# A change to a kernel

A Trainium2 kernel in raw Bass for eight cores. Each change is traced through the code before it is run; then its result is given, and at the end why.

## The inputs

The reference program's inputs, by name, type and shape, before any split over the cores:

~~~text
dense_ctx: float32 [2048, 16]
ids: int32 [2048, 32]
tbl_0: float32 [12500, 256]
tbl_1: float32 [1000, 256]
tbl_2: float32 [1250, 256]
tbl_3: float32 [12500, 256]
tbl_4: float32 [1250, 256]
tbl_5: float32 [1250, 256]
tbl_6: float32 [1000, 256]
tbl_7: float32 [12500, 256]
tbl_8: float32 [12500, 256]
tbl_9: float32 [1250, 256]
tbl_10: float32 [1250, 256]
tbl_11: float32 [1250, 256]
tbl_12: float32 [1250, 256]
tbl_13: float32 [1250, 256]
tbl_14: float32 [1250, 256]
tbl_15: float32 [1250, 256]
tbl_16: float32 [1250, 256]
tbl_17: float32 [12500, 256]
tbl_18: float32 [1000, 256]
tbl_19: float32 [1250, 256]
tbl_20: float32 [12500, 256]
tbl_21: float32 [12500, 256]
tbl_22: float32 [1250, 256]
tbl_23: float32 [1000, 256]
tbl_24: float32 [1000, 256]
tbl_25: float32 [1000, 256]
tbl_26: float32 [1250, 256]
tbl_27: float32 [1250, 256]
tbl_28: float32 [1000, 256]
tbl_29: float32 [1250, 256]
tbl_30: float32 [1250, 256]
tbl_31: float32 [1000, 256]
W_top1: float32 [512, 512]
b_top1: float32 [512]
W_top2: float32 [512, 256]
b_top2: float32 [256]
W_top3: float32 [256, 1]
~~~

## The kernel

This version passes the check below.

~~~python
from contextlib import ExitStack
import concourse.bass as bass
from concourse import mybir
P = 128
F32 = mybir.dt.float32
I32 = mybir.dt.int32
U32 = mybir.dt.uint32
ALU = mybir.AluOpType
ACT = mybir.ActivationFunctionType
CORES = 8
N_FEAT = 32
DEPTH = 256
HALVES = DEPTH // P
N_DENSE = 16
TILES = 2
ROWS = TILES * P
F = N_FEAT
GATHERS = ROWS * F // P
UNITS = GATHERS // 2
UNIT = 2 * P
LAST_UNIT = UNITS - 1
assert UNITS * UNIT == ROWS * F
X_RING = 24
QUAD = P // N_FEAT
Q = P // QUAD
QUADS = TILES * Q
GROUP = 4
BANK_QUADS = 2048 // (4 * N_FEAT)
GROUPS = QUADS // GROUP
TILE_GROUPS = Q // GROUP
K_TILES = 4
B = 8
BLOCKS = ((8, 0), (16, 0), (24, 0), (24, 16))
SQUARES = (8, 24)
EARLY_BLOCKS, LATE_BLOCKS = (1, 2), (0, 3)
T_COLUMNS = (slice(16, 24), slice(24, 32), slice(0, 16))
T_PIECES = len(T_COLUMNS)
WARM_FIRST, WARM_LAST = 28, 8
def quads_until(step):
    return UNIT * max(0, min(step, UNITS)) // F // QUAD
def groups_until(step):
    return quads_until(step) // GROUP
FIRST_DONE = next(step for step in range(UNITS) if quads_until(step) >= Q)
STAGES = (None, None, "turn", "layer1a", "layer1b", "layer2", "layer3")
FIRST_TILE_AT = {FIRST_DONE + k: what for k, what in enumerate(STAGES)}
LAYER1_PARTS = {"layer1a": (0, 1), "layer1b": (2, 3)}
def by_dve(u):
    if FIRST_DONE < u <= FIRST_DONE + 2:
        return False
    return u % 2 == 0 and u != LAST_UNIT
def copied_by_dve(u):
    return sum(by_dve(v) or v == LAST_UNIT for v in range(u))
def copied_by_act(u):
    return sum(not by_dve(v) for v in range(u))
def unit_spans(u):
    spans, at = [], 0
    while at < UNIT:
        row, slot = divmod(UNIT * u + at, F)
        left = UNIT - at
        if slot or left < F:
            piece = (at, row, 1, slot, min(F - slot, left))
        else:
            piece = (at, row, left // F, 0, F)
        spans.append(piece)
        at += piece[2] * piece[4]
    return spans
def row_places():
    return [(q // Q, Q * j + q % Q) for q in range(QUADS) for j in range(QUAD)]
def operand_rows():
    def row(a, b):
        i, m = sorted((a, b))
        return i * (2 * N_FEAT - i - 1) // 2 + (m - i - 1)
    n_pairs = N_FEAT * (N_FEAT - 1) // 2
    rows = []
    for m0, i0 in BLOCKS:
        for m in range(m0, m0 + B):
            for i in range(i0, i0 + 2 * B):
                if m == i:
                    rows.append(n_pairs + B * SQUARES.index(m0) + m - m0)
                elif m0 <= i < m:
                    rows.append(row(i - B, m - B))
                else:
                    rows.append(row(i, m))
    assert sorted(rows) == list(range(n_pairs + N_DENSE))
    return rows
def build(nc, ids, joined, dense, w1, b1, w2, b2, w3, y):
    H1, H2 = w1.shape[2], w2.shape[2]
    M1, M2 = H1 // P, H2 // P
    with ExitStack() as ctx:
        def sb(name, shape, dt=F32):
            return ctx.enter_context(nc.sbuf_tensor(name, shape, dt))
        def ps(name, shape):
            return ctx.enter_context(nc.psum_tensor(name, shape, F32))
        def sem(name):
            return ctx.enter_context(nc.semaphore(name))
        ids_sb = sb("ids_sb", [P, 2, GATHERS], I32)
        rows_sb = sb("rows_sb", [P, GATHERS], U32)
        X = sb("X", [P, X_RING, DEPTH])
        XT = sb("XT", [P, HALVES, ROWS, N_FEAT])
        Z = sb("Z", [P, N_FEAT, Q])
        T = sb("T", [P, 2, N_FEAT, N_FEAT // 2])
        TT = sb("TT", [P, K_TILES, P])
        h1 = sb("h1", [P, M1, P])
        h2 = sb("h2", [P, M2, P])
        y_sb = sb("y_sb", [1, TILES, P])
        dense_sb = sb("dense_sb", [P, TILES, N_DENSE])
        w1_sb = sb("w1_sb", [P, K_TILES, H1])
        w2_sb = sb("w2_sb", [P, M1, H2])
        w3_sb = sb("w3_sb", [P, M2])
        b1_sb = sb("b1_sb", [P, M1])
        b2_sb = sb("b2_sb", [P, M2])
        ident = sb("ident", [P, P])
        below = sb("below", [P, B, B])
        xt_ps = [ps(f"xt_ps{k}", [P, HALVES, UNIT]) for k in range(2)]
        dots_ps = [ps(f"dots_ps{k}", [P, BANK_QUADS, N_FEAT]) for k in range(2)]
        def turned_rows(u, h):
            return xt_ps[h][:, 0, :] if u == LAST_UNIT else xt_ps[u % 2][:, h, :]
        banks = [ps(f"bank{k}", [P, 4, P]) for k in range(4)]
        turn_banks = [banks[0:3], [xt_ps[0][:, :, :].rearrange("p h (k b) -> p (h k) b", b=P),
                                   dots_ps[0][:, :, :].rearrange("p (k q) m -> p k (q m)", k=4),
                                   xt_ps[1][:, :, :].rearrange("p h (k b) -> p (h k) b", b=P)]]
        TURNED_AT = {EARLY_BLOCKS[0]: (0, 0), EARLY_BLOCKS[1]: (1, 0), LATE_BLOCKS[0]: (2, 0), LATE_BLOCKS[1]: (2, 1)}
        H2_BANK = (0, 1)
        Y_BANK = 2
        WARM_BANK = 3
        ids_landed = sem("ids_landed")
        dense_landed = sem("dense_landed")
        w1_landed = sem("w1_landed")
        w2_landed = sem("w2_landed")
        small_landed = sem("small_landed")
        gathered = [sem(f"gathered{g}") for g in range(GATHERS)]
        slots_waited = sem("slots_waited")
        rows_ready = sem("rows_ready")
        ident_zeroed = sem("ident_zeroed")
        ident_ready = sem("ident_ready")
        below_ready = sem("below_ready")
        turned = sem("turned")
        xt_by_dve = sem("xt_by_dve")
        xt_by_act = sem("xt_by_act")
        dots_done = sem("dots_done")
        z_by_dve = sem("z_by_dve")
        z_by_act = sem("z_by_act")
        z_turned = sem("z_turned")
        squares_set = sem("squares_set")
        t_ready = sem("t_ready")
        c_turned = sem("c_turned")
        tt_by_dve = sem("tt_by_dve")
        tt_by_act = sem("tt_by_act")
        h1_summed = sem("h1_summed")
        h1_by_act = sem("h1_by_act")
        h1_by_dve = sem("h1_by_dve")
        h2_summed = sem("h2_summed")
        h2_by_act = sem("h2_by_act")
        h2_by_dve = sem("h2_by_dve")
        y_summed = sem("y_summed")
        y_ready = sem("y_ready")
        y_stored = sem("y_stored")
        block = ctx.enter_context(nc.Block())
        @block.sync
        def _(sp):
            sp.dma_start(ids_sb[:, :, :], ids).then_inc(ids_landed, 16)
            sp.dma_start(dense_sb[:, :, :], dense).then_inc(dense_landed, 16)
            sp.dma_start(w1_sb[:, :, :], w1).then_inc(w1_landed, 16)
            sp.dma_start(w2_sb[:, :, :], w2).then_inc(w2_landed, 16)
            sp.dma_start(b1_sb[:, :], b1).then_inc(small_landed, 16)
            sp.dma_start(b2_sb[:, :], b2).then_inc(small_landed, 16)
            sp.dma_start(w3_sb[:, :], w3).then_inc(small_landed, 16)
            sp.wait_ge(y_ready, TILES)
            sp.dma_start(y, y_sb[:, :, :].rearrange("o t b -> o (t b)")).then_inc(y_stored, 16)
            sp.wait_ge(y_stored, 16)
        @block.gpsimd
        def _(pool):
            pool.memset(ident[:, :], 0.0).then_inc(ident_zeroed, 1)
            pool.wait_ge(ident_zeroed, 1)
            pool.affine_select(out=ident[:, :], in_=ident[:, :], compare_op=ALU.not_equal, fill=1.0,
                               base=0, pattern=[[-1, P]], channel_multiplier=1).then_inc(ident_ready, 1)
            pool.memset(below[:, :, :], 1.0).then_inc(below_ready, 1)
            pool.wait_ge(below_ready, 1)
            pool.affine_select(out=below[:, :, :], in_=below[:, :, :], compare_op=ALU.is_gt, fill=0.0, base=0,
                               pattern=[[1, B], [-1, B]], channel_multiplier=0).then_inc(below_ready, 1)
            pool.wait_ge(rows_ready, 1)
            for g in range(GATHERS):
                if g >= X_RING and g % 2 == 0:
                    pool.wait_ge(turned, (g - X_RING) // 2 + 1)
                    pool.sem_inc(slots_waited, 1)
                pool.indirect_dma_start(
                    X[:, g % X_RING, :], None, joined, bass.IndirectOffsetOnAxis(rows_sb[:, g:g + 1], 0)
                ).then_inc(gathered[g], 16)
        @block.tensor
        def _(pe):
            def wait_copied(u):
                if copied_by_dve(u):
                    pe.wait_ge(xt_by_dve, copied_by_dve(u))
                if copied_by_act(u):
                    pe.wait_ge(xt_by_act, copied_by_act(u))
            def turn_unit(u):
                if u >= 2:
                    wait_copied(u if u == LAST_UNIT else u - 1)
                for e in range(2):
                    g = 2 * u + e
                    pe.wait_ge(gathered[g], 16)
                    for h in range(HALVES):
                        last = pe.transpose(turned_rows(u, h)[:, e * P:(e + 1) * P], X[:, g % X_RING, h * P:(h + 1) * P],
                                            ident[:, :])
                last.then_inc(turned, 1)
            def keep_warm(turns):
                for _ in range(turns):
                    pe.transpose(banks[WARM_BANK][:, 0, :], ident[:, :], ident[:, :])
            def dots(first, end):
                for q in range(first, end):
                    g, place = divmod(q, GROUP)
                    if g >= 2 and place == 0:
                        pe.wait_ge((z_by_dve, z_by_act)[g % 2], g // 2)
                    for h in range(HALVES):
                        for j in range(QUAD):
                            rows = XT[:, h, QUAD * q + j, :]
                            last = pe.matmul(dots_ps[g % 2][Q * j:Q * (j + 1), place, :], rows, rows,
                                             start=(h == 0), stop=(h == HALVES - 1))
                    if place == GROUP - 1:
                        last.then_inc(dots_done, 1)
            def turn_c(t, blocks):
                if t > 0:
                    pe.wait_ge(y_ready, t)
                for k in blocks:
                    bank, place = TURNED_AT[k]
                    m0, i0 = BLOCKS[k]
                    if k in EARLY_BLOCKS:
                        pe.wait_ge(z_turned, T_PIECES * t + EARLY_BLOCKS.index(k) + 1)
                    else:
                        pe.wait_ge(t_ready, t + 1)
                    pe.transpose(turn_banks[t][bank][:, place, :], T[:, i0 // (2 * B), m0:m0 + B, :].rearrange("p m i -> p (m i)"),
                                 ident[:, :]).then_inc(c_turned, 1)
            def layer1(t, m, blocks):
                for k in blocks:
                    if k in EARLY_BLOCKS:
                        pe.wait_ge(tt_by_act, len(EARLY_BLOCKS) * t + EARLY_BLOCKS.index(k) + 1)
                    else:
                        pe.wait_ge(tt_by_dve, t + 1)
                    last = pe.matmul(banks[m][:, m, :], w1_sb[:, k, m * P:(m + 1) * P], TT[:, k, :],
                                     start=(k == EARLY_BLOCKS[0]), stop=(k == LATE_BLOCKS[-1]))
                if LATE_BLOCKS[-1] in blocks:
                    last.then_inc(h1_summed, 1)
            def layer2(t):
                for k in range(M1):
                    if k == 0:
                        pe.wait_ge(h1_by_dve, M1 // 2 * t + 1)
                    pe.wait_ge((h1_by_act, h1_by_dve)[k % 2], M1 // 2 * t + k // 2 + 1)
                    for m in range(M2):
                        last = pe.matmul(banks[H2_BANK[m]][:, m, :], w2_sb[:, k, m * P:(m + 1) * P], h1[:, k, :],
                                         start=(k == 0), stop=(k == M1 - 1))
                        if k == M1 - 1:
                            last.then_inc(h2_summed, 1)
            def layer3(t):
                for k in range(M2):
                    pe.wait_ge((h2_by_act, h2_by_dve)[k], t + 1)
                    last = pe.matmul(banks[Y_BANK][0:1, 3, :], w3_sb[:, k:k + 1], h2[:, k, :],
                                     start=(k == 0), stop=(k == M2 - 1))
                last.then_inc(y_summed, 1)
            pe.wait_ge(ident_ready, 1)
            keep_warm(WARM_FIRST)
            for step in range(UNITS):
                turn_unit(step)
                if quads_until(step) > quads_until(step - 1):
                    wait_copied(step)
                    dots(quads_until(step - 1), quads_until(step))
                what = FIRST_TILE_AT.get(step)
                if what == "turn":
                    turn_c(0, EARLY_BLOCKS + LATE_BLOCKS)
                if what == "layer1a":
                    pe.wait_ge(w1_landed, 16)
                    pe.wait_ge(w2_landed, 16)
                    pe.wait_ge(small_landed, 48)
                for m in LAYER1_PARTS.get(what, ()):
                    layer1(0, m, EARLY_BLOCKS + LATE_BLOCKS)
                if what == "layer2":
                    layer2(0)
                if what == "layer3":
                    layer3(0)
            wait_copied(UNITS)
            dots(quads_until(UNITS - 1), QUADS)
            keep_warm(WARM_LAST)
            turn_c(TILES - 1, EARLY_BLOCKS)
            for k in EARLY_BLOCKS:
                for m in range(M1):
                    layer1(TILES - 1, m, (k,))
                    if k == EARLY_BLOCKS[1] and m == 0:
                        turn_c(TILES - 1, LATE_BLOCKS)
            for m in range(M1):
                layer1(TILES - 1, m, LATE_BLOCKS)
            layer2(TILES - 1)
            layer3(TILES - 1)
        def copy_turned(engine_copy, u):
            for at, row, rows, slot, slots in unit_spans(u):
                done = engine_copy(XT[:, :, row:row + rows, slot:slot + slots],
                                   xt_ps[u % 2][:, :, at:at + rows * slots].rearrange("p h (b f) -> p h b f", f=slots))
            return done
        def copy_last_turned(engine_copy, h):
            for at, row, rows, slot, slots in unit_spans(LAST_UNIT):
                done = engine_copy(XT[:, h, row:row + rows, slot:slot + slots],
                                   turned_rows(LAST_UNIT, h)[:, at:at + rows * slots].rearrange("p (b f) -> p b f", f=slots))
            return done
        def copy_dots(engine_copy, g):
            first = GROUP * g % Q
            return engine_copy(Z[:, :, first:first + GROUP].rearrange("p m q -> p q m"), dots_ps[g % 2][:, 0:GROUP, :])
        @block.vector
        def _(dve):
            def group_dots(g):
                dve.wait_ge(dots_done, g + 1)
                copy_dots(dve.tensor_copy, g).then_inc(z_by_dve, 1)
            def turn_z(t):
                dve.wait_ge(z_by_dve, TILE_GROUPS // 2 * (t + 1))
                dve.wait_ge(z_by_act, TILE_GROUPS // 2 * (t + 1))
                if t > 0:
                    dve.wait_ge(c_turned, K_TILES * t)
                for columns in T_COLUMNS:
                    dve.transpose(T[:, :, columns, :].rearrange("p c m i -> p m c i"), Z[:, columns, :]).then_inc(z_turned, 1)
                if t == 0:
                    dve.wait_ge(below_ready, 2)
                    dve.wait_ge(dense_landed, 16)
                dve.wait_ge(z_turned, T_PIECES * (t + 1))
                def square(m):
                    return T[:, m // (2 * B), m:m + B, m % (2 * B):m % (2 * B) + B]
                for m in SQUARES:
                    done = dve.copy_predicated(square(m), below[:, :, :].bitcast(U32), square(m - B))
                done.then_inc(squares_set, 1)
                dve.wait_ge(squares_set, t + 1)
                for s, m in enumerate(SQUARES):
                    half = T[:, m // (2 * B), :, :].rearrange("p m i -> p (m i)")
                    at = m * 2 * B + m % (2 * B)
                    diagonal = half[:, at:at + (B - 1) * (2 * B + 1) + 1:2 * B + 1]
                    done = dve.tensor_copy(diagonal, dense_sb[:, t, B * s:B * s + B])
                done.then_inc(t_ready, 1)
            def operand(t):
                dve.wait_ge(c_turned, K_TILES * (t + 1))
                dve.tensor_copy(TT[:, 0:K_TILES:3, :], turn_banks[t][2][:, 0:2, :]).then_inc(tt_by_dve, 1)
            def relu1(t, m):
                dve.wait_ge(h1_summed, M1 * t + m + 1)
                dve.tensor_scalar(h1[:, m, :], banks[m][:, m, :], b1_sb[:, m:m + 1], 0.0,
                                  ALU.add, ALU.max).then_inc(h1_by_dve, 1)
            def relu2(t):
                m = 1
                dve.wait_ge(h2_summed, M2 * t + m + 1)
                dve.tensor_scalar(h2[:, m, :], banks[H2_BANK[m]][:, m, :], b2_sb[:, m:m + 1], 0.0,
                                  ALU.add, ALU.max).then_inc(h2_by_dve, 1)
            dve.wait_ge(ids_landed, 16)
            dve.tensor_tensor(rows_sb[:, :], ids_sb[:, 0, :], ids_sb[:, 1, :], ALU.add).then_inc(rows_ready, 1)
            for step in range(UNITS):
                if by_dve(step):
                    dve.wait_ge(turned, step + 1)
                    copy_turned(dve.tensor_copy, step).then_inc(xt_by_dve, 1)
                if step == LAST_UNIT:
                    dve.wait_ge(turned, step + 1)
                    copy_last_turned(dve.tensor_copy, 0).then_inc(xt_by_dve, 1)
                for g in range(groups_until(step - 1), groups_until(step)):
                    if g % 2 == 0:
                        group_dots(g)
                    if g == TILE_GROUPS - 1:
                        turn_z(0)
                what = FIRST_TILE_AT.get(step)
                if what == "turn":
                    operand(0)
                if what == "layer1a":
                    dve.wait_ge(small_landed, 48)
                for m in LAYER1_PARTS.get(what, ()):
                    if m % 2 == 1:
                        relu1(0, m)
                if what == "layer2":
                    relu2(0)
            for g in range(groups_until(UNITS - 1), GROUPS):
                if g % 2 == 0:
                    group_dots(g)
            turn_z(TILES - 1)
            operand(TILES - 1)
            for m in range(1, M1, 2):
                relu1(TILES - 1, m)
            relu2(TILES - 1)
        @block.scalar
        def _(act):
            def copy(dst, src):
                return act.activation(dst, src, ACT.Copy)
            def group_dots(g):
                act.wait_ge(dots_done, g + 1)
                if g == TILE_GROUPS + 1:
                    act.wait_ge(z_turned, T_PIECES)
                copy_dots(copy, g).then_inc(z_by_act, 1)
            def operand(t):
                for e, k in enumerate(EARLY_BLOCKS):
                    act.wait_ge(c_turned, K_TILES * t + e + 1)
                    copy(TT[:, k, :], turn_banks[t][e][:, 0, :]).then_inc(tt_by_act, 1)
            def relu1(t, m):
                act.wait_ge(h1_summed, M1 * t + m + 1)
                act.activation(h1[:, m, :], banks[m][:, m, :], ACT.Relu,
                               bias=b1_sb[:, m:m + 1]).then_inc(h1_by_act, 1)
            def relu2(t):
                m = 0
                act.wait_ge(h2_summed, M2 * t + m + 1)
                act.activation(h2[:, m, :], banks[H2_BANK[m]][:, m, :], ACT.Relu,
                               bias=b2_sb[:, m:m + 1]).then_inc(h2_by_act, 1)
            def out(t):
                act.wait_ge(y_summed, t + 1)
                copy(y_sb[:, t, :], banks[Y_BANK][0:1, 3, :]).then_inc(y_ready, 1)
            for step in range(UNITS):
                if step == LAST_UNIT:
                    act.wait_ge(turned, step + 1)
                    copy_last_turned(copy, 1).then_inc(xt_by_act, 1)
                elif not by_dve(step):
                    act.wait_ge(turned, step + 1)
                    copy_turned(copy, step).then_inc(xt_by_act, 1)
                for g in range(groups_until(step - 1), groups_until(step)):
                    if g % 2 == 1:
                        group_dots(g)
                what = FIRST_TILE_AT.get(step)
                if what == "turn":
                    operand(0)
                if what == "layer1a":
                    act.wait_ge(small_landed, 48)
                for m in LAYER1_PARTS.get(what, ()):
                    if m % 2 == 0:
                        relu1(0, m)
                if what == "layer2":
                    relu2(0)
                if what == "layer3":
                    out(0)
            for g in range(groups_until(UNITS - 1), GROUPS):
                if g % 2 == 1:
                    group_dots(g)
            operand(TILES - 1)
            for m in range(0, M1, 2):
                relu1(TILES - 1, m)
            relu2(TILES - 1)
            out(TILES - 1)
def kernel(**inputs):
    import numpy as np
    import concourse.bacc as bacc
    from concourse.bass_utils import run_bass_kernel_spmd
    nc = bacc.Bacc("TRN2", target_bir_lowering=False, num_devices=1)
    per_core = [{} for _ in range(CORES)]
    def given(name, parts):
        parts = [np.ascontiguousarray(a) for a in parts]
        for arrays, a in zip(per_core, parts):
            arrays[name] = a
        return nc.dram_tensor(name, parts[0].shape, mybir.dt.from_np(parts[0].dtype), kind="ExternalInput").ap()
    def same(name, a):
        return given(name, [np.ascontiguousarray(a)] * CORES)
    joined = [np.asarray(inputs[f"tbl_{f}"]) for f in range(N_FEAT)]
    before = np.cumsum([0] + [t.shape[0] for t in joined[:-1]]).astype(np.int32)
    def pairs(a):
        return a.reshape(GATHERS, P).T
    ids_in = np.asarray(inputs["ids"])
    assert ids_in.shape[0] == CORES * ROWS
    ids = ids_in.reshape(CORES, ROWS, F)
    before = pairs(np.broadcast_to(before, (ROWS, F)))
    ids = given("ids", [np.stack([pairs(ids[c]), before], axis=1) for c in range(CORES)])
    joined = same("joined", np.concatenate(joined, axis=0))
    tile, lane = np.array(row_places()).T
    dense_in = np.asarray(inputs["dense_ctx"]).reshape(CORES, ROWS, N_DENSE)
    dense = np.empty((CORES, P, TILES, N_DENSE), dense_in.dtype)
    dense[:, lane, tile] = dense_in
    dense = given("dense_ctx", list(dense))
    def by_partition(w):
        return w.reshape(-1, P, w.shape[1]).transpose(1, 0, 2)
    w1 = same("w1", by_partition(np.asarray(inputs["W_top1"])[operand_rows()]))
    b1 = same("b1", np.asarray(inputs["b_top1"]).reshape(-1, P).T)
    w2 = same("w2", by_partition(np.asarray(inputs["W_top2"])))
    b2 = same("b2", np.asarray(inputs["b_top2"]).reshape(-1, P).T)
    w3 = same("w3", np.asarray(inputs["W_top3"]).reshape(-1, P).T)
    y = nc.dram_tensor("y", (1, ROWS), F32, kind="ExternalOutput").ap()
    build(nc, ids, joined, dense, w1, b1, w2, b2, w3, y)
    result = run_bass_kernel_spmd(nc, per_core, core_ids=list(range(CORES)))
    y = np.stack([r["y"][0] for r in result.results])
    return y[:, tile * P + lane].reshape(-1, 1)
~~~

## The check

Each version is built for the chip and then run in the instruction-level simulator with its race detector on. The run must end, and the outputs must be finite and agree with the reference within bounds. A version can fail by a data race, a semaphore race, a deadlock, NaN or inf, wrong values, a read of memory that it has not written, or a refusal by the build. The simulator fills memory that was never written with NaN and refuses most reads of bytes that still belong to an earlier tile.

## Change 1, to the kernel above

~~~diff
--- before.py
+++ after.py
@@ -36,6 +36,7 @@
 T_COLUMNS = (slice(16, 24), slice(24, 32), slice(0, 16))
 T_PIECES = len(T_COLUMNS)
 WARM_FIRST, WARM_LAST = 28, 8
+WARM_COPYING, WARM_GATHERING = 6, 5
 def quads_until(step):
     return UNIT * max(0, min(step, UNITS)) // F // QUAD
 def groups_until(step):
@@ -256,13 +257,18 @@
                     last = pe.matmul(banks[Y_BANK][0:1, 3, :], w3_sb[:, k:k + 1], h2[:, k, :],
                                      start=(k == 0), stop=(k == M2 - 1))
                 last.then_inc(y_summed, 1)
+            def what_follows(step):
+                return step != LAST_UNIT and step not in FIRST_TILE_AT
             pe.wait_ge(ident_ready, 1)
             keep_warm(WARM_FIRST)
             for step in range(UNITS):
                 turn_unit(step)
+                keep_warm(WARM_COPYING)
                 if quads_until(step) > quads_until(step - 1):
                     wait_copied(step)
                     dots(quads_until(step - 1), quads_until(step))
+                if what_follows(step):
+                    keep_warm(WARM_GATHERING)
                 what = FIRST_TILE_AT.get(step)
                 if what == "turn":
                     turn_c(0, EARLY_BLOCKS + LATE_BLOCKS)
~~~

### Trace

1. Hunks in order.
 - Hunk 1 adds the constants `WARM_COPYING, WARM_GATHERING = 6, 5`.
 - Hunk 2 adds `what_follows(step)`, false at `LAST_UNIT` and at keys of `FIRST_TILE_AT`.
 - It also adds `keep_warm(WARM_COPYING)` after `turn_unit(step)` on every step, and `keep_warm(WARM_GATHERING)` after the dots where `what_follows` holds.
 - Both calls write `banks[3][:, 0, :]` from `ident`. No semaphore, tensor or shape is added.

2. Numbers. `GATHERS` = 256·32/128 = 64, `UNITS` = 32, `LAST_UNIT` = 31. `quads_until(s)` = 2s and `Q` = 32, so `FIRST_DONE` = 16. The keys are 16, 17 (None), 18 turn, 19 layer1a, 20 layer1b, 21 layer2, 22 layer3. The gathering warmups run at steps 0–15 and 23–30; the copying warmups run at 0–31.

3. Operand legality. The warm transpose is the one already used by `keep_warm(WARM_FIRST)`: fp32 128×128 from SBUF into 512 bytes of one PSUM bank. `ident` is complete before it, closed by `pe.wait_ge(ident_ready, 1)`. The output is read by nobody, so its values cannot reach `y`.

4. Can the added transposes disturb a semaphore? They carry no `then_inc`. In `turn_unit` the increment stays on `last`, the last data transpose, and `dots` puts its own on its last matmul. Every wait keeps its count, and no new wait exists, so no cycle is added.

5. Who else uses bank 3? `turn_banks[0]` is `banks[0:3]`, `H2_BANK` is 0 and 1, and `Y_BANK` is 2. `layer1` writes `banks[m][:, m, :]` with m = 3 at step 20, since `LAYER1_PARTS["layer1b"]` is (2, 3). The reader is the vector engine: `relu1(0, 3)` reads `banks[3][:, 3, :]`. Columns 0–127 and 384–511 are disjoint bytes of the same 2 KiB bank, over the same four quadrants.

6. Does a warm transpose break an accumulation? It may clear the bank's written-bits, but `layer1(0, 3, EARLY_BLOCKS + LATE_BLOCKS)` opens and closes its four-matmul group with no warmup inside. In the tail no `keep_warm` follows `turn_c(TILES - 1, EARLY_BLOCKS)`. Values stay right.

7. First trips. At steps 0 and 1 `turn_unit` has no copy wait; six warm transposes follow, then five more. No other engine touches bank 3 yet. At step 20 the six warmups precede `layer1(0, 3)` on the same queue, and nothing has read bank 3 before, so that step is clean.

8. Step 21: is the warmup ordered after `relu1(0, 3)`? TensorE runs `layer1(0, 3)` at step 20, incrementing `h1_summed` to 4, which releases the vector engine's read. TensorE then enters `turn_unit(21)`, which calls `wait_copied(20)`.
 - `copied_by_dve(20)` counts units 0, 2, …, 16 (18 goes to scalar) = 9.
 - `copied_by_act(20)` = 11, units up to 19.
 - The vector engine's program at step 20 is: copy unit 20 (`xt_by_dve` = 10), no even group (g = 9 is odd), then `relu1(0, 3)`.
 
 The wait for 9 therefore says nothing about that read.

9. Other orderings before the warmup: `gathered[42]` and `gathered[43]` depend on Pool's `turned` wait, (42−24)/2+1 = 10, long past and independent of the vector read. The first wait that covers the read is in `layer2`, `(h1_by_act, h1_by_dve)[k % 2]` at k = 3, requiring `h1_by_dve` ≥ 2. That comes after `keep_warm(WARM_COPYING)` and after the dots of step 21. `what_follows` excludes only the five-turn call, not this one.

10. So at step 21 a TensorE write to bank 3 and a VectorE read of bank 3 are unordered. The Trainium skill's PSUM page says two engines on one bank × quadrant raise a collision even at disjoint columns, and that the guard must be by bank and quadrant. The code respects this elsewhere: in `layer2`, `if k == 0: pe.wait_ge(h1_by_dve, ...)` holds back bank 1's write until `relu1(0, 1)` has read it.

11. Remaining places. At step 22 and later the warmups follow `layer2`'s wait for `h1_by_dve` ≥ 2, so `relu1(0, 3)` is behind them. For tile 1, `layer1` comes after all warmups on the same queue, so its readers meet none. The only exposure is step 21.

12. Weighing. Values, counts and legality hold. One fault remains: the six transposes at step 21 into bank 3 against `relu1(0, 3)`, with no semaphore between. Gather waits may separate them in time, but they are not an ordering. The forecast is a data race by PSUM bank conflict; the residual chance of a pass is a detector that compares bytes or actual times only.

Verdict before the run: it fails with a data race (chance of passing: 21 in 100).

### Result

The version failed with a data race.

~~~text
PsumBankConflict: PSUM bank conflict (core 0): DVE READ(bank3) and the earlier PE WRITE(bank3) both use PSUM bank 7, partitions 0-31, and nothing orders them: the earlier instruction is PE instruction #668 and engine DVE is only synchronized with PE instructions through #658.
Prior Instruction I-1128 :  PE Matmult out=[dt.float32@bank3_set:[[512, 128], [1, 128]]] in=[dt.float32@ident_set:[[128, 128], [1, 128]], dt.float32@ident_set:[[128, 128], [1, 128]]] start_tensor_calc=True stop_tensor_calc=True is_transpose=True tile_size=(128, 128) tile_position=(0, 0) 
Current Instruction I-1668 : DVE TensorScalarPtr wait:S[h1_summed]>=4 out=[dt.float32@h1_set+384:[[512, 128], [1, 128]]] in=[dt.float32@bank3_set+384:[[512, 128], [1, 128]], dt.float32@b1_sb_set+3:[[4, 128], [1, 1]], 0] op0=AluOpType.add reverse0=False op1=AluOpType.max reverse1=False apply_transpose=False is_tensor_scalar_addr=False is_scalar_tensor_tensor=False is_tensor_tensor_scan=False negate_second_output=False  update:S[h1_by_dve]++1
~~~

## Trying a fix

Step 8 found this fault: PE #668 is a step-21 warm transpose into `bank3`, and the DVE read is `relu1(0, 3)`, waiting for `h1_summed` >= 4, which covers PE only through #658. The warmup needs that read's `h1_by_dve` count first.

~~~diff
--- before.py
+++ after.py
@@ -264,4 +264,6 @@
             for step in range(UNITS):
                 turn_unit(step)
+                if FIRST_TILE_AT.get(step) == "layer2":
+                    pe.wait_ge(h1_by_dve, M1 // 2)
                 keep_warm(WARM_COPYING)
                 if quads_until(step) > quads_until(step - 1):
~~~

`h1_by_dve` reaches 2 only when `relu1(0, 3)` has completed, so all six step-21 transposes follow the read, and every warmup is kept. The vector engine needs only TensorE work through step 20 to give that count, so no cycle arises. Later increments wait for tile 1's `h1_summed`, hence are ordered after this wait. The remaining risk is a second conflict hidden behind the first, but bank 3 has no other reader before the last warmup. Chance of passing: 94 in 100.

The patched version passed the check.

The pass confirms that one wait at step 21 clears the conflict and brings no deadlock or second fault in the simulator; the patched version was not run on a chip. It cures the fault and keeps every warmup. It gives up an overlap: at step 21 the warmups and the `dots` behind them now wait for `relu1(0, 3)`. Skipping the copying warmups at that step alone would also serve.

## Why change 1 failed

The rule that decides the case is on the Trainium skill's PSUM page: two engines in one bank × quadrant at once collide, even at disjoint columns, so a semaphore has to order them.

In the original kernel nothing wrote bank 3 between `layer1(0, 3)` and `layer2`'s wait for `h1_by_dve`.

A chip would be harmed if the two overlap: the page gives a collision error and mostly wrong data for the reader.

The trace in hindsight. Step 8 decided it, with steps 9 and 10. Recounting gives 9 for `copied_by_dve(20)`, 11 for `copied_by_act(20)`, 10 for the Pool wait and 2 for `layer2` at k = 3.

The result settles step 12's doubt: the detector works by bank and by ordering, as the pair touches columns 0–127 and 384–511. Step 11 named step 21 as the only exposure. The patched version keeps the warmups of all steps and adds a wait at that step alone, and its pass agrees.

To carry over. When filler TensorE writes are added to a loop, list for each trip the last earlier VectorE and ScalarE access to any column of the target PSUM bank in the quadrants that the filler writes, and find the wait that puts each such access before the filler; disjoint columns do not help.
